# Re-timing of the sequence-mixer phase: slot positions of the per-batch pre, norm and post steps on ScalarE, VectorE and TensorE, and an earlier spread of C

A Trainium2 kernel in raw Bass, reviewed for correctness before it was run.

## The reference

~~~python
import numpy as np
import jax
import jax.numpy as jnp
def _softmax(x, axis=-1):
    return jax.nn.softmax(x, axis=axis)
def _gelu(x):
    return jax.nn.gelu(x, approximate=True)
def _silu(x):
    return jax.nn.silu(x)
def _sigmoid(x):
    return jax.nn.sigmoid(x)
def _layernorm(x, axis=-1, eps=1e-05):
    m = jnp.mean(x, axis=axis, keepdims=True)
    v = jnp.var(x, axis=axis, keepdims=True)
    return (x - m) / jnp.sqrt(v + eps)
def _scatter_add(tgt, idx, src, axis=0):
    return tgt.at[idx].add(src)
def _segment_sum(src, seg, n):
    return jax.ops.segment_sum(src, seg, n)
kernel_name = 'mk_sandwich_d1_jaxref_r8_9686e9'
def setup_inputs(seed: int=0):
    np.random.seed(seed)
    _w = jnp.asarray
    def _L0_attn_setup():
        import jax, jax.numpy as jnp
        import numpy as np
        from jax import lax
        D_MODEL = 128
        D_INNER = 256
        D_STATE = 16
        DT_RANK = 128
        K = 4
        EPS = 1e-05
        def _layer_norm(x, w, b):
            mu = jnp.mean(x, axis=-1, keepdims=True)
            var = jnp.mean(jnp.square(x - mu), axis=-1, keepdims=True)
            return (x - mu) * lax.rsqrt(var + EPS) * w + b
        def _causal_depthwise_conv(x, w, b):
            L = x.shape[1]
            xp = jnp.pad(x, ((0, 0), (K - 1, 0), (0, 0)))
            out = b
            for k in range(K):
                out = out + w[:, k] * xp[:, k:k + L, :]
            return out
        def _selective_scan(u, delta, A, B, C, D):
            deltaA = jnp.exp(jnp.einsum('bld,dn->bldn', delta, A))
            deltaBu = jnp.einsum('bld,bln,bld->bldn', delta, B, u)
            bsz, _, d, n = deltaA.shape
            def step(h, inp):
                dA, dBu, Ct = inp
                h = dA * h + dBu
                y = jnp.einsum('bdn,bn->bd', h, Ct)
                return (h, y)
            h0 = jnp.zeros((bsz, d, n), u.dtype)
            _, ys = lax.scan(step, h0, (deltaA.transpose(1, 0, 2, 3), deltaBu.transpose(1, 0, 2, 3), C.transpose(1, 0, 2)))
            y = ys.transpose(1, 0, 2)
            return y + u * D
        key = jax.random.key(seed)
        ks = jax.random.split(key, 12)
        x = jax.random.normal(ks[0], (2, 128, D_MODEL), dtype=jnp.float32)
        norm_w = jnp.ones((D_MODEL,), jnp.float32)
        norm_b = jnp.zeros((D_MODEL,), jnp.float32)
        in_proj_w = jax.random.normal(ks[1], (D_MODEL, 2 * D_INNER), jnp.float32) * D_MODEL ** (-0.5)
        conv_w = jax.random.normal(ks[2], (D_INNER, K), jnp.float32) * K ** (-0.5)
        conv_b = jnp.zeros((D_INNER,), jnp.float32)
        x_proj_w = jax.random.normal(ks[3], (D_INNER, DT_RANK + 2 * D_STATE), jnp.float32) * D_INNER ** (-0.5)
        dt_init_std = DT_RANK ** (-0.5)
        dt_proj_w = jax.random.uniform(ks[4], (DT_RANK, D_INNER), jnp.float32, -dt_init_std, dt_init_std)
        dt = jnp.exp(jax.random.uniform(ks[5], (D_INNER,), jnp.float32) * (np.log(0.1) - np.log(0.001)) + np.log(0.001))
        dt_proj_b = dt + jnp.log(-jnp.expm1(-dt))
        A_log = jax.random.normal(ks[6], (D_INNER, D_STATE), jnp.float32)
        D_param = jax.random.normal(ks[7], (D_INNER,), jnp.float32)
        out_proj_w = jax.random.normal(ks[8], (D_INNER, D_MODEL), jnp.float32) * D_INNER ** (-0.5)
        return dict(x=x, norm_w=norm_w, norm_b=norm_b, in_proj_w=in_proj_w, conv_w=conv_w, conv_b=conv_b, x_proj_w=x_proj_w, dt_proj_w=dt_proj_w, dt_proj_b=dt_proj_b, A_log=A_log, D_param=D_param, out_proj_w=out_proj_w)
    _L0_attn_in = _L0_attn_setup()
    def _L0_ffn_setup():
        import jax, jax.numpy as jnp
        import numpy as np
        E, H, I, TOP_K = (16, 128, 256, 4)
        ALPHA, LIMIT = (1.702, 7.0)
        BLK = 32
        FP4_LUT = jnp.array([0.0, 0.5, 1.0, 1.5, 2.0, 3.0, 4.0, 6.0, -0.0, -0.5, -1.0, -1.5, -2.0, -3.0, -4.0, -6.0], dtype=jnp.float32)
        def dequant_mxfp4(blocks, scales, in_dim):
            e, o, _ = blocks.shape
            lo = (blocks & 15).astype(jnp.int32)
            hi = (blocks >> 4).astype(jnp.int32)
            codes = jnp.stack([lo, hi], axis=-1).reshape(e, o, in_dim)
            vals = FP4_LUT[codes]
            scale = jnp.exp2(scales.astype(jnp.float32) - 127.0)
            w = vals.reshape(e, o, in_dim // BLK, BLK) * scale[..., None]
            return w.reshape(e, o, in_dim)
        def moe_forward(hidden_states, router_weight, router_bias, gate_proj_bias, up_proj_bias, down_proj_bias, gate_proj_blocks, gate_proj_scales, up_proj_blocks, up_proj_scales, down_proj_blocks, down_proj_scales):
            b, s, h = hidden_states.shape
            x = hidden_states.reshape(-1, h)
            t = x.shape[0]
            logits = x @ router_weight.T + router_bias
            top_v, top_i = jax.lax.top_k(logits, TOP_K)
            probs = jax.nn.softmax(top_v, axis=-1)
            routing = jnp.zeros((t, E), dtype=x.dtype).at[jnp.arange(t)[:, None], top_i].set(probs)
            wg = dequant_mxfp4(gate_proj_blocks, gate_proj_scales, h)
            wu = dequant_mxfp4(up_proj_blocks, up_proj_scales, h)
            wd = dequant_mxfp4(down_proj_blocks, down_proj_scales, I)
            gate = jnp.einsum('th,eih->eti', x, wg) + gate_proj_bias[:, None, :]
            up = jnp.einsum('th,eih->eti', x, wu) + up_proj_bias[:, None, :]
            gate = jnp.minimum(gate, LIMIT)
            up = jnp.clip(up, -LIMIT, LIMIT)
            glu = gate * jax.nn.sigmoid(gate * ALPHA)
            inter = (up + 1.0) * glu
            out_e = jnp.einsum('eti,ehi->eth', inter, wd) + down_proj_bias[:, None, :]
            out = jnp.einsum('eth,te->th', out_e, routing)
            return out.reshape(b, s, h)
        key = jax.random.key(seed)
        ks = jax.random.split(key, 10)
        inp = {'hidden_states': jax.random.normal(ks[0], (1, 128, H), dtype=jnp.float32), 'router_weight': jax.random.normal(ks[1], (E, H), dtype=jnp.float32) * 0.02, 'router_bias': jax.random.normal(ks[2], (E,), dtype=jnp.float32) * 0.02, 'gate_proj_bias': jax.random.normal(ks[3], (E, I), dtype=jnp.float32) * 0.02, 'up_proj_bias': jax.random.normal(ks[4], (E, I), dtype=jnp.float32) * 0.02, 'down_proj_bias': jax.random.normal(ks[5], (E, H), dtype=jnp.float32) * 0.02, 'gate_proj_blocks': jax.random.randint(ks[6], (E, I, H // 2), 0, 32, dtype=jnp.int32).astype(jnp.uint8), 'up_proj_blocks': jax.random.randint(ks[7], (E, I, H // 2), 0, 32, dtype=jnp.int32).astype(jnp.uint8), 'down_proj_blocks': jax.random.randint(ks[8], (E, H, I // 2), 0, 32, dtype=jnp.int32).astype(jnp.uint8), 'gate_proj_scales': jax.random.randint(jax.random.fold_in(key, 20), (E, I, H // BLK), 120, 128, dtype=jnp.int32).astype(jnp.uint8), 'up_proj_scales': jax.random.randint(jax.random.fold_in(key, 21), (E, I, H // BLK), 120, 128, dtype=jnp.int32).astype(jnp.uint8), 'down_proj_scales': jax.random.randint(jax.random.fold_in(key, 22), (E, H, I // BLK), 120, 128, dtype=jnp.int32).astype(jnp.uint8)}
        return inp
    _L0_ffn_in = _L0_ffn_setup()
    _d = {'L0_attn_x': _L0_attn_in['x'], 'L0_attn_norm_w': _L0_attn_in['norm_w'], 'L0_attn_norm_b': _L0_attn_in['norm_b'], 'L0_attn_in_proj_w': _L0_attn_in['in_proj_w'], 'L0_attn_conv_w': _L0_attn_in['conv_w'], 'L0_attn_conv_b': _L0_attn_in['conv_b'], 'L0_attn_x_proj_w': _L0_attn_in['x_proj_w'], 'L0_attn_dt_proj_w': _L0_attn_in['dt_proj_w'], 'L0_attn_dt_proj_b': _L0_attn_in['dt_proj_b'], 'L0_attn_A_log': _L0_attn_in['A_log'], 'L0_attn_D_param': _L0_attn_in['D_param'], 'L0_attn_out_proj_w': _L0_attn_in['out_proj_w'], 'L0_ffn_router_weight': _L0_ffn_in['router_weight'], 'L0_ffn_router_bias': _L0_ffn_in['router_bias'], 'L0_ffn_gate_proj_bias': _L0_ffn_in['gate_proj_bias'], 'L0_ffn_up_proj_bias': _L0_ffn_in['up_proj_bias'], 'L0_ffn_down_proj_bias': _L0_ffn_in['down_proj_bias'], 'L0_ffn_gate_proj_blocks': _L0_ffn_in['gate_proj_blocks'], 'L0_ffn_gate_proj_scales': _L0_ffn_in['gate_proj_scales'], 'L0_ffn_up_proj_blocks': _L0_ffn_in['up_proj_blocks'], 'L0_ffn_up_proj_scales': _L0_ffn_in['up_proj_scales'], 'L0_ffn_down_proj_blocks': _L0_ffn_in['down_proj_blocks'], 'L0_ffn_down_proj_scales': _L0_ffn_in['down_proj_scales']}
    _x0 = _d['L0_attn_x']
    _d['L0_attn_x'] = jax.random.normal(jax.random.fold_in(jax.random.key(seed), 1), (16, 512, 128), dtype=_x0.dtype)
    del _x0
    return _d
def reference(L0_attn_x, L0_attn_norm_w, L0_attn_norm_b, L0_attn_in_proj_w, L0_attn_conv_w, L0_attn_conv_b, L0_attn_x_proj_w, L0_attn_dt_proj_w, L0_attn_dt_proj_b, L0_attn_A_log, L0_attn_D_param, L0_attn_out_proj_w, L0_ffn_router_weight, L0_ffn_router_bias, L0_ffn_gate_proj_bias, L0_ffn_up_proj_bias, L0_ffn_down_proj_bias, L0_ffn_gate_proj_blocks, L0_ffn_gate_proj_scales, L0_ffn_up_proj_blocks, L0_ffn_up_proj_scales, L0_ffn_down_proj_blocks, L0_ffn_down_proj_scales):
    def _L0_attn_ref(x, norm_w, norm_b, in_proj_w, conv_w, conv_b, x_proj_w, dt_proj_w, dt_proj_b, A_log, D_param, out_proj_w):
        import jax, jax.numpy as jnp
        import numpy as np
        from jax import lax
        D_MODEL = 128
        D_INNER = 256
        D_STATE = 16
        DT_RANK = 128
        K = 4
        EPS = 1e-05
        def _layer_norm(x, w, b):
            mu = jnp.mean(x, axis=-1, keepdims=True)
            var = jnp.mean(jnp.square(x - mu), axis=-1, keepdims=True)
            return (x - mu) * lax.rsqrt(var + EPS) * w + b
        def _causal_depthwise_conv(x, w, b):
            L = x.shape[1]
            xp = jnp.pad(x, ((0, 0), (K - 1, 0), (0, 0)))
            out = b
            for k in range(K):
                out = out + w[:, k] * xp[:, k:k + L, :]
            return out
        def _selective_scan(u, delta, A, B, C, D):
            deltaA = jnp.exp(jnp.einsum('bld,dn->bldn', delta, A))
            deltaBu = jnp.einsum('bld,bln,bld->bldn', delta, B, u)
            bsz, _, d, n = deltaA.shape
            def step(h, inp):
                dA, dBu, Ct = inp
                h = dA * h + dBu
                y = jnp.einsum('bdn,bn->bd', h, Ct)
                return (h, y)
            h0 = jnp.zeros((bsz, d, n), u.dtype)
            _, ys = lax.scan(step, h0, (deltaA.transpose(1, 0, 2, 3), deltaBu.transpose(1, 0, 2, 3), C.transpose(1, 0, 2)))
            y = ys.transpose(1, 0, 2)
            return y + u * D
        residual = x
        h = _layer_norm(x, norm_w, norm_b)
        xr = h @ in_proj_w
        xs, res = (xr[..., :D_INNER], xr[..., D_INNER:])
        xs = _causal_depthwise_conv(xs, conv_w, conv_b)
        xs = jax.nn.silu(xs)
        A = -jnp.exp(A_log)
        xp = xs @ x_proj_w
        dr = xp[..., :DT_RANK]
        Bm = xp[..., DT_RANK:DT_RANK + D_STATE]
        Cm = xp[..., DT_RANK + D_STATE:]
        delta = jax.nn.softplus(dr @ dt_proj_w + dt_proj_b)
        y = _selective_scan(xs, delta, A, Bm, Cm, D_param)
        y = y * jax.nn.silu(res)
        return y @ out_proj_w + residual
    def _L0_ffn_ref(hidden_states, router_weight, router_bias, gate_proj_bias, up_proj_bias, down_proj_bias, gate_proj_blocks, gate_proj_scales, up_proj_blocks, up_proj_scales, down_proj_blocks, down_proj_scales):
        import jax, jax.numpy as jnp
        import numpy as np
        E, H, I, TOP_K = (16, 128, 256, 4)
        ALPHA, LIMIT = (1.702, 7.0)
        BLK = 32
        FP4_LUT = jnp.array([0.0, 0.5, 1.0, 1.5, 2.0, 3.0, 4.0, 6.0, -0.0, -0.5, -1.0, -1.5, -2.0, -3.0, -4.0, -6.0], dtype=jnp.float32)
        def dequant_mxfp4(blocks, scales, in_dim):
            e, o, _ = blocks.shape
            lo = (blocks & 15).astype(jnp.int32)
            hi = (blocks >> 4).astype(jnp.int32)
            codes = jnp.stack([lo, hi], axis=-1).reshape(e, o, in_dim)
            vals = FP4_LUT[codes]
            scale = jnp.exp2(scales.astype(jnp.float32) - 127.0)
            w = vals.reshape(e, o, in_dim // BLK, BLK) * scale[..., None]
            return w.reshape(e, o, in_dim)
        def moe_forward(hidden_states, router_weight, router_bias, gate_proj_bias, up_proj_bias, down_proj_bias, gate_proj_blocks, gate_proj_scales, up_proj_blocks, up_proj_scales, down_proj_blocks, down_proj_scales):
            b, s, h = hidden_states.shape
            x = hidden_states.reshape(-1, h)
            t = x.shape[0]
            logits = x @ router_weight.T + router_bias
            top_v, top_i = jax.lax.top_k(logits, TOP_K)
            probs = jax.nn.softmax(top_v, axis=-1)
            routing = jnp.zeros((t, E), dtype=x.dtype).at[jnp.arange(t)[:, None], top_i].set(probs)
            wg = dequant_mxfp4(gate_proj_blocks, gate_proj_scales, h)
            wu = dequant_mxfp4(up_proj_blocks, up_proj_scales, h)
            wd = dequant_mxfp4(down_proj_blocks, down_proj_scales, I)
            gate = jnp.einsum('th,eih->eti', x, wg) + gate_proj_bias[:, None, :]
            up = jnp.einsum('th,eih->eti', x, wu) + up_proj_bias[:, None, :]
            gate = jnp.minimum(gate, LIMIT)
            up = jnp.clip(up, -LIMIT, LIMIT)
            glu = gate * jax.nn.sigmoid(gate * ALPHA)
            inter = (up + 1.0) * glu
            out_e = jnp.einsum('eti,ehi->eth', inter, wd) + down_proj_bias[:, None, :]
            out = jnp.einsum('eth,te->th', out_e, routing)
            return out.reshape(b, s, h)
        return moe_forward(hidden_states, router_weight, router_bias, gate_proj_bias, up_proj_bias, down_proj_bias, gate_proj_blocks, gate_proj_scales, up_proj_blocks, up_proj_scales, down_proj_blocks, down_proj_scales)
    x = L0_attn_x
    x = x + _layernorm(_L0_attn_ref(_layernorm(x, axis=-1), L0_attn_norm_w, L0_attn_norm_b, L0_attn_in_proj_w, L0_attn_conv_w, L0_attn_conv_b, L0_attn_x_proj_w, L0_attn_dt_proj_w, L0_attn_dt_proj_b, L0_attn_A_log, L0_attn_D_param, L0_attn_out_proj_w), axis=-1)
    x = x + _layernorm(_L0_ffn_ref(_layernorm(x, axis=-1), L0_ffn_router_weight, L0_ffn_router_bias, L0_ffn_gate_proj_bias, L0_ffn_up_proj_bias, L0_ffn_down_proj_bias, L0_ffn_gate_proj_blocks, L0_ffn_gate_proj_scales, L0_ffn_up_proj_blocks, L0_ffn_up_proj_scales, L0_ffn_down_proj_blocks, L0_ffn_down_proj_scales), axis=-1)
    return x
_drawn_inputs = setup_inputs
def setup_inputs(seed=0):
    import zlib
    import numpy as np
    out = dict(_drawn_inputs(seed))
    spreads = {'L0_attn_norm_w': (1.0, 0.2), 'L0_attn_norm_b': (0.0, 0.1), 'L0_attn_conv_b': (0.0, 0.1)}
    factors = {'L0_ffn_gate_proj_bias': 37.09,
     'L0_ffn_up_proj_bias': 36.474,
     'L0_ffn_down_proj_bias': 64.0}
    for name, (base, spread) in spreads.items():
        noise = np.random.default_rng([zlib.crc32(name.encode()), seed]).standard_normal(out[name].shape)
        drawn = base * np.exp(spread * noise) if base else spread * noise
        out[name] = jnp.asarray(drawn.astype(out[name].dtype))
    for name, factor in factors.items():
        out[name] = (out[name] * factor).astype(out[name].dtype)
    return out
~~~

## The kernel before

This version passed the check below.

Parts that the change does not touch are left out, as marked.

~~~python
from contextlib import ExitStack
import concourse.bass as bass
from concourse import mybir
F32, BF16, I32, U32, U8 = (mybir.dt.float32, mybir.dt.bfloat16, mybir.dt.int32,
                           mybir.dt.uint32, mybir.dt.uint8)
ALU = mybir.AluOpType
ACT = mybir.ActivationFunctionType
AX = mybir.AxisListType
P = 128
NB, L, DM = 16, 512, 128
DI, NS, TAPS = 256, 16, 4
HALF = DI // P
JT = L // P
TOKENS = NB * L
NE, FI, TOPK = 16, 256, 4
FH = FI // P
EPS = 1e-5
GATE_MAX, SIG_SCALE = 7.0, 1.702
TILE = 256
REGION = TOKENS + TILE
NT = TOKENS * TOPK // TILE + NE
ROW = 3 * DM + 4
ID, WEIGHT = 3 * DM // 2, 3 * DM // 2 + 1
NO_TOKEN = 1 << 20
CHUNKS, CW = 12, 1024
LN_EPS_N = JT
def build(nc, x, norm_w, norm_b, in_w, conv_w, conv_b, xp_w, dt_w, dt_b, a_log, d_par, out_w,
          rt_w, rt_b, g_bias, u_bias, d_bias, g_blk, g_scl, u_blk, u_scl, d_blk, d_scl, out):
    rows_d = nc.dram_tensor("expert_rows", ((NE + 1) * REGION, ROW // 2), U32).ap()
    yk_d = nc.dram_tensor("expert_out", (TOKENS * TOPK, DM), F32).ap()
    x1_d = nc.dram_tensor("x_mid", (NB, L, DM), F32).ap()
    with ExitStack() as ctx:
        def sb(name, shape, dt=F32):
            return ctx.enter_context(nc.sbuf_tensor(name, shape, dt))
# ... lines 35 to 46 left out
def setup_phase(nc, keep, g_blk, g_scl, u_blk, u_scl, d_blk, d_scl, g_bias, u_bias, d_bias):
    ident, identb, w_all = keep["ident"], keep["identb"], keep["w_all"]
    with ExitStack() as ctx:
        def sb(name, shape, dt=F32):
            return ctx.enter_context(nc.sbuf_tensor(name, shape, dt))
        def sem(name):
            return ctx.enter_context(nc.semaphore(name))
        CB = CW // 2
# ... lines 55 to 66 left out
        wps = [ctx.enter_context(nc.psum_tensor(f"wps{i}", [P, CW], BF16)) for i in range(2)]
# ... lines 68 to 71 left out
        def _(sp):
            EC = NE // 4
# ... lines 74 to 112 left out
        STEPS = 11
# ... lines 114 to 189 left out
def mamba_phase(nc, keep, x, norm_w, norm_b, in_w, conv_w, conv_b, xp_w, dt_w, dt_b, a_log,
# ... lines 191 to 193 left out
    RING = 4
    AHEAD = 2
    LAG = 3
    with ExitStack() as ctx:
        def sb(name, shape, dt=F32):
            return ctx.enter_context(nc.sbuf_tensor(name, shape, dt))
        def bank(name):
            return ctx.enter_context(nc.psum_tensor(name, [P, 512], F32))
        def sem(name):
            return ctx.enter_context(nc.semaphore(name))
# ... lines 204 to 277 left out
        names = """w_in w_dve w_act w_pool xa_in xb_in x1_ready x1_out
            pre var_ready r1_ready q_ready r2_ready h_ready hT_ps hT_ready xs_ps xs_ready res_ps
            sres_ready silu_ready dr_ps bc_ps dr_ready hi_ready r_ready s_ready dt_ps z_ready
            ln_ready pre_act rs_act sp_pre delta_ready du_ready
# ... lines 282 to 286 left out
        S = {n: sem(n) for n in names}
        block = ctx.enter_context(nc.Block())
        PRE, POST, META = 6, 18, 9
        POST_ACT = 2
# ... lines 291 to 298 left out
        def early(b, k):
            return isinstance(b, int) and b < k
        def late(b, k):
            return isinstance(b, int) and b >= NB - k
        def following(b, p, n, k):
            if n + k < NS:
                return b, p, n + k
            return None if late(b, 1) else (b + 1, 1 - p, n + k - NS)
        NW = 16
# ... lines 308 to 347 left out
        def _(act):
# ... lines 349 to 368 left out
            def pre_xs(b, p, h):
                if h == 0 and not early(b, 1):
                    act.wait_ge(S["silu_ready"], b)
                act.wait_ge(S["xs_ps"], 2 * b + h + 1)
# ... lines 373 to 388 left out
            def pre_z(b, p, h):
                if h == 0 and not early(b, 1):
                    act.wait_ge(S["delta_ready"], b)
                act.wait_ge(S["dt_ps"], 2 * b + h + 1)
# ... lines 393 to 396 left out
                if not early(b, 1):
                    act.wait_ge(S["r_ready"], b)
                nc.scalar.activation(bcf[:], pP[0:96, :], ACT.Copy)
                nc.scalar.activation(bcs[:, p], pP[0:96, :], ACT.Copy
                                     ).then_inc(S["hi_ready"], 1)
            def pre_softplus(b, p):
                act.wait_ge(S["z_ready"], 2 * b + 2)
                nc.scalar.activation(az[:], zt[:], ACT.Abs).then_inc(S["pre_act"], 1)
                act.wait_ge(S["pre_act"], 2 * b + 1)
                nc.scalar.activation(az[:], az[:], ACT.Exp, scale=-1.0
                                     ).then_inc(S["pre_act"], 1)
            def pre_softplus_ln(b, p):
                act.wait_ge(S["pre_act"], 2 * b + 2)
                nc.scalar.activation(az[:], az[:], ACT.Ln, bias=one_col[:]
                                     ).then_inc(S["ln_ready"], 1)
            def decay(b, p, n):
                g = b * NS + n
                if n == 0:
                    act.wait_ge(S["delta_ready"], b + 1)
                if not early(g, RING):
                    act.wait_ge(S["h_done"], g - RING + 1)
                buf = dA[:, n % RING]
                nc.scalar.activation(buf[:, 0:L], delta[:, p, 0:L], ACT.Exp,
                                     scale=a_neg[:, 0, n:n + 1])
                nc.scalar.activation(buf[:, L + 1:], delta[:, p, L + 1:], ACT.Exp,
                                     scale=a_neg[:, 1, n:n + 1]).then_inc(S["da_ready"], 1)
            def copy_c(b, p, n):
                g = b * NS + n
                act.wait_ge(S["c_ps"], g + 1)
                if not early(g, RING):
                    act.wait_ge(S["hc_ready"], g - RING + 1)
                nc.scalar.activation(cs[:, n % RING], pC[n % 2][:], ACT.Copy
                                     ).then_inc(S["cs_ready"], 1)
            def post_rstd(b, ready, v, l, r, done, k):
                act.wait_ge(ready, b + 1)
                nc.scalar.activation(l[:], v[:, :, 1], ACT.Ln, bias=eps_col[:]
                                     ).then_inc(S["post_act"], 1)
                act.wait_ge(S["post_act"], POST_ACT * b + k)
                nc.scalar.activation(r[:], l[:], ACT.Exp, scale=-0.5).then_inc(done, 1)
            def post_xnT(b, p):
                act.wait_ge(S["xnT_ps"], b + 1)
                nc.scalar.activation(xnT[:], pQ[:], ACT.Copy).then_inc(S["xnT_ready"], 1)
            def post_hi(b, p):
                if not early(b, 1):
                    act.wait_ge(S["meta"], (b - 1) * META + 3)
                nc.scalar.activation(rows[:, p, :, 0:DM], xn[:], ACT.Copy
                                     ).then_inc(S["rhi_ready"], 1)
            def post_lg(b):
                act.wait_ge(S["lg_ps"], b + 1)
                if not early(b, 1):
                    act.wait_ge(S["m_ready"], b)
                nc.scalar.activation(lg[:].rearrange("p j e -> p (j e)"), pQ[:, 0:JT * NE],
                                     ACT.Copy).then_inc(S["lg_done"], 1)
            def post_rank(b):
                act.wait_ge(S["rk_ps"], b + 1)
                if not early(b, 1):
                    act.wait_ge(S["slots_ready"], b)
                nc.scalar.activation(rk[:], pQ[:, 0:(JT + 1) * NE], ACT.Copy
                                     ).then_inc(S["rk_done"], 1)
            def post_mid(b, p):
                act.wait_ge(S["rr_ready"], b + 1)
                nc.scalar.activation(rows[:, p, :, DM:2 * DM], rest[:], ACT.Copy
                                     ).then_inc(S["rmid_ready"], 1)
            def post_exp(b):
                act.wait_ge(S["d_ready"], b + 1)
                nc.scalar.activation(ex[:], dl[:], ACT.Exp).then_inc(S["ex_ready"], 1)
            def pre(b, p, slot):
                if slot == 0:
                    pre_hT(b, p)
                elif slot == 2:
                    pre_xs(b, p, 0)
                elif slot == 4:
                    pre_xs(b, p, 1)
                elif slot == 6:
                    pre_res(b, p, 0)
                    pre_res(b, p, 1)
                elif slot == 7:
                    pre_silu(b, p)
                elif slot == 9:
                    pre_dr(b, p)
                elif slot == 10:
                    pre_z(b, p, 0)
                    pre_z(b, p, 1)
                    pre_softplus(b, p)
                elif slot == 11:
                    pre_softplus_ln(b, p)
                    pre_bc(b, p)
            def norm(b, p, slot):
                if slot == 10:
                    pre_r1(b, p)
                elif slot == 12:
                    pre_r2(b, p)
            def post(b, p, slot):
                if slot == 7:
                    post_rstd(b, S["ov_ready"], mv2, lnv2, rr2, S["or_ready"], 1)
                elif slot == 9:
                    post_rstd(b, S["xv_ready"], mv3, lnv3, rr3, S["xr_ready"], 2)
                elif slot == 12:
                    post_xnT(b, p)
                    post_lg(b)
                    post_hi(b, p)
                elif slot == 14:
                    post_exp(b)
                    post_mid(b, p)
                    post_rank(b)
            def batch(b, p):
                for n in range(NS):
                    ahead = following(b, p, n, AHEAD)
                    if ahead:
                        decay(*ahead)
                    after = following(b, p, n, 1)
                    if after:
                        copy_c(*after)
                    if not early(b, 1):
                        post(b - 1, 1 - p, n)
                    if not late(b, 1):
                        pre(b + 1, 1 - p, n)
                    if not late(b, 2):
                        norm(b + 2, p, n)
            exp_ln_tables()
            act.wait_ge(S["w_in"], NW * 16)
            nc.scalar.activation(a_neg[:], a_neg[:], ACT.Exp).then_inc(S["w_act"], 1)
            act.wait_ge(S["w_pool"], 12)
            act.wait_ge(S["w_dve"], 7)
            for b in range(2):
                pre_r1(b, b)
                pre_r2(b, b)
            for slot in range(NS):
                pre(0, 0, slot)
            for n in range(AHEAD):
                decay(0, 0, n)
            copy_c(0, 0, 0)
            schedule(act, batch)
            for slot in range(NS):
                post(NB - 1, 1, slot)
        @block.gpsimd
        def _(pool):
            def scaled_state(b, n):
                g = b * NS + n
                pool.wait_ge(S["h_done"], g + 1)
                pool.wait_ge(S["cs_ready"], g + 1)
                if not early(g, RING):
                    pool.wait_ge(S["hc_used"], g - RING + 1)
                nc.gpsimd.tensor_tensor(
                    hc[:, n % RING].rearrange("p (h l) -> p h l", h=HALF),
                    hs[:, n % RING].rearrange("p (h l) -> p h l", h=HALF),
                    cs[:, n % RING].rearrange("p (o l) -> p o l", o=1).to_broadcast([P, HALF, L]),
                    ALU.mult).then_inc(S["hc_ready"], 1)
            def scatter(b, p, k, j):
                words = rows[:].bitcast(U32)[:, p]
                if j == 0:
                    if k == 0:
                        pool.wait_ge(S["rows_ready"], b + 1)
                        pool.wait_ge(S["slots_ready"], b + 1)
                        if not early(b, 1):
                            pool.wait_ge(S["meta"], b * META)
                        pool.sem_inc(S["passed"], 1)
                        nc.gpsimd.tensor_copy(words[:, :, ID], idb[:]).then_inc(S["meta"], 1)
                    else:
                        pool.wait_ge(S["sc_done"], b * 256 + 64 * k)
                        pool.sem_inc(S["passed"], 1)
                        nc.gpsimd.tensor_scalar(words[:, :, ID], words[:, :, ID], 1, None,
                                                ALU.add).then_inc(S["meta"], 1)
                    nc.gpsimd.tensor_copy(words[:, :, WEIGHT].bitcast(F32), wts[:, p, :, k]
                                          ).then_inc(S["meta"], 1)
                    pool.wait_ge(S["meta"], b * META + 2 * k + 2)
                    pool.sem_inc(S["passed"], 1)
                    if k == TOPK - 1:
                        nc.gpsimd.tensor_scalar(idb[:], idb[:], TOPK * L, None, ALU.add
                                                ).then_inc(S["meta"], 1)
                c = j * TOPK + k
                nc.gpsimd.indirect_dma_start(
# ... lines 569 to 599 left out
        def _(dve):
# ... lines 601 to 614 left out
            def pre_stats(b, p):
                dve.wait_ge(S["xa_in"], b * 16 + 16)
                if not early(b, 2):
                    dve.wait_ge(S["skip_ready"], b - 1)
                stats(xa, st, S["pre"], b * PRE)
                aggregate(mv[:, p], st, S["var_ready"])
            def pre_q(b, p):
                dve.wait_ge(S["r1_ready"], b + 1)
                nc.vector.tensor_tensor(qv[:], mv[:, p, :, 1], r1[:, p], ALU.mult
                                        ).then_inc(S["pre"], 1)
                dve.wait_ge(S["pre"], b * PRE + 5)
                nc.vector.tensor_tensor(qv[:], qv[:], r1[:, p], ALU.mult
                                        ).then_inc(S["q_ready"], 1)
            def pre_norm(b, p):
                dve.wait_ge(S["r2_ready"], b + 1)
                nc.vector.tensor_tensor(r12[:], r1[:, p], r2[:], ALU.mult
                                        ).then_inc(S["pre"], 1)
                dve.wait_ge(S["pre"], b * PRE + 6)
                if not early(b, 1):
                    dve.wait_ge(S["hT_ps"], b)
# ... lines 635 to 715 left out
                                        ).then_inc(S["rr_ready"], 1)
            def post_lo(b, p):
                dve.wait_ge(S["rmid_ready"], b + 1)
                nc.vector.tensor_tensor(rows[:, p, :, 2 * DM:3 * DM], rest[:],
                                        rows[:, p, :, DM:2 * DM], ALU.subtract
                                        ).then_inc(S["rows_ready"], 1)
            def post_top(b):
                dve.wait_ge(S["lg_done"], b + 1)
                dve.sem_inc(S["passed"], 1)
                for j in range(JT):
                    last = nc.vector.max(top[:, j], lg[:, j])
                last.then_inc(S["post"], 1)
                dve.wait_ge(S["post"], b * POST + 10)
                dve.sem_inc(S["passed"], 1)
                for j in range(JT):
                    last = nc.vector.max_index(topi[:, j], top[:, j], lg[:, j])
                last.then_inc(S["post"], 1)
                nc.vector.tensor_tensor(dl[:], top[:, :, 0:TOPK],
                                        top[:, :, 0:1].to_broadcast([P, JT, TOPK]), ALU.subtract
                                        ).then_inc(S["d_ready"], 1)
                dve.wait_ge(S["post"], b * POST + 11)
                nc.vector.tensor_copy(topf[:], topi[:, :, 0:TOPK]).then_inc(S["post"], 1)
                dve.wait_ge(S["post"], b * POST + 12)
                hotf = hot[:].rearrange("p j k e -> p (j k) e")
                nc.vector.tensor_tensor(
                    hotf, iota_e[:].rearrange("p (o e) -> p o e", o=1).to_broadcast(
                        [P, JT * TOPK, NE]),
                    topf[:].rearrange("p j (k o) -> p (j k) o", o=1).to_broadcast(
                        [P, JT * TOPK, NE]), ALU.is_equal).then_inc(S["post"], 1)
                dve.wait_ge(S["post"], b * POST + 13)
                with nc.allow_low_precision(reason="sums of at most one 1: exact in bf16"):
                    for j in range(JT):
                        last = nc.vector.tensor_reduce(picked[:, j],
                                                       hot[:, j].rearrange("p k e -> p e k"),
                                                       AX.X, ALU.add)
                last.then_inc(S["m_ready"], 1)
            def post_slots(b, p):
                dve.wait_ge(S["ex_ready"], b + 1)
                nc.vector.tensor_reduce(sm[:], ex[:], AX.X, ALU.add).then_inc(S["post"], 1)
                dve.wait_ge(S["post"], b * POST + 14)
                nc.vector.reciprocal(rc[:], sm[:]).then_inc(S["post"], 1)
                dve.wait_ge(S["post"], b * POST + 15)
                if not early(b, 1):
                    dve.wait_ge(S["meta"], (b - 1) * META + 3)
                nc.vector.tensor_tensor(
                    wts[:, p], ex[:],
                    rc[:].rearrange("p (j o) -> p j o", o=1).to_broadcast([P, JT, TOPK]),
                    ALU.mult)
                dve.wait_ge(S["rk_done"], b + 1)
                nc.vector.tensor_tensor(
                    pos[:], rk[:, 0:JT * NE].rearrange("p (j e) -> p j e", e=NE),
                    base[:].rearrange("p (o e) -> p o e", o=1).to_broadcast([P, JT, NE]),
                    ALU.add).then_inc(S["post"], 1)
                dve.wait_ge(S["post"], b * POST + 16)
                nc.vector.tensor_tensor(base[:], base[:], rk[:, JT * NE:], ALU.add)
                for j in range(JT):
                    last = nc.vector.tensor_tensor(
                        hp[:, j], hot[:, j],
                        pos[:, j:j + 1].to_broadcast([P, TOPK, NE]), ALU.mult)
                last.then_inc(S["post"], 1)
                dve.wait_ge(S["post"], b * POST + 17)
                nc.vector.tensor_reduce(slf[:], hp[:].rearrange("p j k e -> p (j k) e"), AX.X,
                                        ALU.add).then_inc(S["post"], 1)
                dve.wait_ge(S["post"], b * POST + 18)
                nc.vector.tensor_copy(slu[:, p], slf[:]).then_inc(S["slots_ready"], 1)
            def pre(b, p, slot):
                if slot == 12:
                    pre_delta(b, p)
                elif slot == 14:
                    pre_split(b, p)
            def norm(b, p, slot):
                if slot == 9:
                    pre_stats(b, p)
                elif slot == 11:
                    pre_q(b, p)
                elif slot == 14:
                    pre_norm(b, p)
            def post(b, p, slot):
                if slot == 2:
                    post_y(b, p)
                elif slot == 6:
                    post_o(b)
                elif slot == 8:
                    post_x1(b)
                elif slot == 10:
                    post_xn(b)
                elif slot == 13:
                    post_top(b)
                    post_rest(b, p)
                elif slot == 15:
                    post_lo(b, p)
                    post_slots(b, p)
            def batch(b, p):
                for n in range(NS):
                    after = following(b, p, n, 1)
                    if after:
                        drive(*after)
                    scan(b, n)
                    if n == 9:
                        skip(b, p)
                    if not late(b, 1):
                        pre(b + 1, 1 - p, n)
                    if not late(b, 2):
                        norm(b + 2, p, n)
                    if not early(b, 1):
                        post(b - 1, 1 - p, n)
            dve.wait_ge(S["w_in"], NW * 16)
            dve.wait_ge(S["w_act"], 1)
            nc.vector.tensor_scalar(a_neg[:], a_neg[:], -1.0, None, ALU.mult
                                    ).then_inc(S["w_dve"], 1)
            for k in range(TAPS):
                nc.vector.tensor_tensor(wc[:, k], wx[:, 0:DI], cw[:, :, k], ALU.mult
                                        ).then_inc(S["w_dve"], 1)
            for h in range(HALF):
                nc.vector.tensor_copy(
                    xpw3[:, h], xpw[:, h:h + 1, P:].to_broadcast([P, 3, 2 * NS])
                    ).then_inc(S["w_dve"], 1)
            dve.wait_ge(S["w_pool"], 12)
            for b in range(2):
                for slot in range(NS):
                    norm(b, b, slot)
            for slot in range(NS):
                pre(0, 0, slot)
            drive(0, 0, 0)
            schedule(dve, batch)
            for slot in range(NS):
                post(NB - 1, 1, slot)
        @block.tensor
        def _(pe):
            mm = nc.tensor.matmul
            def pre_hT(b, p):
                pe.wait_ge(S["h_ready"], b + 1)
                if not early(b, 1):
                    pe.wait_ge(S["hi_ready"], b)
                for j in range(JT):
                    last = nc.tensor.transpose(pP[:, j * P:(j + 1) * P], hn[:, j, :], ident[:])
                last.then_inc(S["hT_ps"], 1)
            def pre_in(b, p, h, taps):
                if taps[0] == 0:
                    if h == 0:
                        pe.wait_ge(S["hT_ready"], b + 1)
                    else:
                        pe.wait_ge(S["xs_ready"], 2 * b + 1)
                for k in taps:
                    last = mm(pP[:], wc[:, k, h * P:(h + 1) * P], hT[:, k:k + L],
                              start=(k == 0), stop=(k == TAPS - 1))
                if taps[-1] == TAPS - 1:
                    last.then_inc(S["xs_ps"], 1)
            def pre_res(b, p, h):
                if h == 0:
                    pe.wait_ge(S["xs_ready"], 2 * b + 2)
                else:
                    pe.wait_ge(S["sres_ready"], 2 * b + 1)
                mm(pP[:], wx[:, DI + h * P:DI + (h + 1) * P], hT[:, TAPS - 1:], start=True,
                   stop=True).then_inc(S["res_ps"], 1)
            def pre_dr(b, p):
# ... lines 872 to 886 left out
                    last = mm(pP[0:96, :], xpw3[:, h].rearrange("p t n -> p (t n)"),
                              xs[:, p, h], start=(h == 0), stop=(h == HALF - 1))
                last.then_inc(S["bc_ps"], 1)
            def spread_b(b, p, n):
                g = b * NS + n
                if n == 0:
                    pe.wait_ge(S["s_ready"], b + 1)
                if not early(g, 2):
                    pe.wait_ge(S["dbu_ready"], g - 1)
                mm(pB[n % 2][:], sel[:, n, :], bcs[:, p], start=True, stop=True
                   ).then_inc(S["b_ps"], 1)
            def spread_c(b, p, n):
                g = b * NS + n
                if not early(g, 2):
                    pe.wait_ge(S["cs_ready"], g - 1)
                mm(pC[n % 2][:], sel[:, NS + n, :], bcs[:, p], start=True, stop=True
                   ).then_inc(S["c_ps"], 1)
            def gather_state(b, n, h):
                g = b * NS + n
                if h == 0:
                    pe.wait_ge(S["hc_ready"], g + 1)
                    if n == 0 and not early(b, 1):
                        pe.wait_ge(S["y_evac"], b)
                last = mm(pY[h][:], ident[:], hc[:, n % RING, h * L:(h + 1) * L],
                          start=(n == 0), stop=(n == NS - 1))
                if h == HALF - 1:
                    last.then_inc(S["hc_used"], 1)
            def post_out(b):
                pe.wait_ge(S["y3_ready"], b + 1)
                if not early(b, 1):
                    pe.wait_ge(S["rk_done"], b)
                for j in range(JT):
                    for h in range(HALF):
                        last = mm(pQ[:, j * DM:(j + 1) * DM],
                                  y2[:, h * L + j * P:h * L + (j + 1) * P], ow[:, h],
                                  start=(h == 0), stop=(h == HALF - 1))
                last.then_inc(S["op_ps"], 1)
            def post_xnT(b):
                pe.wait_ge(S["xn_ready"], b + 1)
                pe.wait_ge(S["o_ready"], b + 1)
                for j in range(JT):
                    last = nc.tensor.transpose(pQ[:, j * P:(j + 1) * P], xn[:, j, :], ident[:])
                last.then_inc(S["xnT_ps"], 1)
            def post_logits(b):
                pe.wait_ge(S["xnT_ready"], b + 1)
                for j in range(JT):
                    mm(pQ[:, j * NE:(j + 1) * NE], xnT[:, j * P:(j + 1) * P], rtw[:],
                       start=True, stop=False)
                    last = mm(pQ[:, j * NE:(j + 1) * NE], keep["ones_row"][:], rtb[:],
                              start=False, stop=True)
                last.then_inc(S["lg_ps"], 1)
            def post_rank(b):
                pe.wait_ge(S["m_ready"], b + 1)
                pe.wait_ge(S["lg_done"], b + 1)
                for j in range(JT):
                    for i in range(j + 1):
                        mm(pQ[:, j * NE:(j + 1) * NE], (tri if i == j else onesb)[:],
                           picked[:, i], start=(i == 0), stop=(i == j))
                for i in range(JT):
                    last = mm(pQ[:, JT * NE:(JT + 1) * NE], onesb[:], picked[:, i],
                              start=(i == 0), stop=(i == JT - 1))
                last.then_inc(S["rk_ps"], 1)
            def first_of(b, p, slot, pre, post):
                if pre and slot == 0:
                    pre_hT(b + 1, 1 - p)
                elif pre and slot == 1:
                    pre_in(b + 1, 1 - p, 0, (0, 1))
                elif pre and slot == 2:
                    pre_in(b + 1, 1 - p, 0, (2, 3))
                elif pre and slot == 3:
                    pre_in(b + 1, 1 - p, 1, (0, 1))
                elif pre and slot == 4:
                    pre_in(b + 1, 1 - p, 1, (2, 3))
                elif post and slot == 5:
                    post_out(b - 1)
                elif pre and slot == 6:
                    pre_res(b + 1, 1 - p, 0)
                elif pre and slot == 9:
                    pre_dr(b + 1, 1 - p)
                elif pre and slot == 10:
                    pre_dt(b + 1, 1 - p, 0)
                elif pre and slot == 11:
                    pre_bc(b + 1, 1 - p)
                elif post and slot == 12:
                    post_xnT(b - 1)
            def second_of(b, p, slot, pre, post):
                if pre and slot == 6:
                    pre_res(b + 1, 1 - p, 1)
                elif pre and slot == 10:
                    pre_dt(b + 1, 1 - p, 1)
                elif post and slot == 12:
                    post_logits(b - 1)
                elif post and slot == 14:
                    post_rank(b - 1)
            def batch(b, p):
                pre, post = not late(b, 1), not early(b, 1)
                for n in range(NS):
                    after, second = following(b, p, n, 1), following(b, p, n, 2)
                    if second:
                        spread_b(*second)
                    if n >= LAG:
                        first_of(b, p, n, pre, post)
                    before = (b, n - LAG) if n >= LAG else (b - 1, NS + n - LAG)
                    if n >= LAG or post:
                        gather_state(*before, 0)
                    if after:
                        spread_c(*after)
                    if n >= LAG or post:
                        gather_state(*before, 1)
                    if n < LAG:
                        first_of(b, p, n, pre, post)
                    second_of(b, p, n, pre, post)
            pe.wait_ge(S["w_dve"], 7)
            pe.wait_ge(S["w_pool"], 12)
            for slot in range(NS):
                first_of(-1, 1, slot, True, False)
                second_of(-1, 1, slot, True, False)
            spread_b(0, 0, 0)
            spread_b(0, 0, 1)
            spread_c(0, 0, 0)
            schedule(pe, batch)
            for n in range(NS - LAG, NS):
                for h in range(HALF):
                    gather_state(NB - 1, n, h)
            for slot in range(NS):
                first_of(NB, 0, slot, False, True)
                second_of(NB, 0, slot, False, True)
def expert_phase(nc, keep, rows_d, yk_d):
    identb, w_all = keep["identb"], keep["w_all"]
    RING = 4
    with ExitStack() as ctx:
        def sb(name, shape, dt=F32):
            return ctx.enter_context(nc.sbuf_tensor(name, shape, dt))
        def bank(name, dt=F32):
            return ctx.enter_context(nc.psum_tensor(name, [P, 2048 // (4 if dt == F32 else 2)],
                                                    dt))
        def sem(name):
            return ctx.enter_context(nc.semaphore(name))
        cnt = sb("cnt", [1, NE])
        cnti = sb("cnti", [1, NE], I32)
        ntile = sb("ntile", [1, NE])
        cum = sb("cum", [1, NE])
        ones_e = sb("ones_e", [1, NE])
        first = sb("first", [1, NE])
        ti = sb("ti", [1, NT])
        cmp = sb("cmp", [1, NT, NE])
        ef = sb("ef", [1, NT])
        valid = sb("valid", [1, NT])
        rowf = sb("rowf", [1, NT])
        tab_e = sb("tab_e", [1, NT], I32)
        tab_r = sb("tab_r", [1, NT], I32)
        endi = sb("endi", [1, NE], I32)
        pad = sb("pad", [P, 2, ROW], BF16)
        xr = sb("xr", [P, RING, 2, ROW], BF16)
        xT = sb("xT", [P, 2, 3 * TILE], BF16)
        gt = sb("gt", [P, 2, FH * TILE])
        sg = sb("sg", [P, 2, FH * TILE])
        ut = sb("ut", [P, 2, FH * TILE])
        it = sb("it", [P, 2, FH * TILE])
        yo = sb("yo", [P, 2, 2, DM])
        wd32 = sb("wd32", [P, NE * FH * DM])
        pX = [bank(f"pX{i}", BF16) for i in range(2)]
        pG = [bank(f"pG{i}") for i in range(2)]
        pU = [bank(f"pU{i}") for i in range(2)]
        pO = [bank(f"pO{i}") for i in range(2)]
        wd_ready = sem("wd_ready")
        padded, pad_made, t_link, table_ready, xT_ps, xT_ready, g_ps, u_ps = (
            sem(n) for n in ("padded", "pad_made", "t_link", "table_ready", "xT_ps", "xT_ready",
                             "g_ps", "u_ps"))
        g_ready, u_ready, sg_ready, glu_ready, it_ready, o_ps, y_ready, e_passed = (
            sem(n) for n in ("g_ready", "u_ready", "sg_ready", "glu_ready", "it_ready", "o_ps",
                             "y_ready", "e_passed"))
        rows_in = [sem(f"rows_in{r}") for r in range(RING)]
        y_out = [sem(f"y_out{q}") for q in range(2)]
        block = ctx.enter_context(nc.Block())
        def schedule(eng, tile):
            for t in range(RING):
                tile(t, t)
            with eng.Fori(1, NT // RING - 1) as i:
                for u in range(RING):
                    tile(i * RING + u, u)
            for t in range(NT - RING, NT):
                tile(t, t % RING)
        def early(t, k):
            return isinstance(t, int) and t < k
        def scattered(t, u):
            if isinstance(t, int):
                return 32 * (t // 2 + 1)
            return (t - u % 2) * 16 + 32
        @block.sync
        def _(sp):
            def tile(t, u):
# ... lines 1079 to 1118 left out
        def _(act):
# ... lines 1120 to 1132 left out
            def tile(t, u):
# ... lines 1134 to 1137 left out
                nc.scalar.activation(sg[:, q], gt[:, q], ACT.Sigmoid, scale=SIG_SCALE
                                     ).then_inc(sg_ready, 1)
                if not (isinstance(t, int) and t == NT - 1):
                    evac_x(t + 1, 1 - q)
                if not early(t, 1):
# ... lines 1143 to 1218 left out
        def _(pe):
# ... lines 1220 to 1259 left out
            def tile(t, u):
                q = u % 2
                gate_up(t, q)
                if not (isinstance(t, int) and t == NT - 1):
                    r = (u + 1) % RING
                    turns = (16 * ((t + 1) // RING + 1) if isinstance(t, int)
# ... lines 1266 to 1274 left out
def combine_phase(nc, keep, yk_d, x1_d, out):
    with ExitStack() as ctx:
        def sb(name, shape, dt=F32):
            return ctx.enter_context(nc.sbuf_tensor(name, shape, dt))
        def sem(name):
            return ctx.enter_context(nc.semaphore(name))
        SETS = 4
# ... lines 1282 to 1304 left out
        def early(c, k):
            return isinstance(c, int) and c < k
        def arrived(c, u):
            return (16 * (c // SETS + 1) if isinstance(c, int)
# ... lines 1309 to 1388 left out
_INS = ['L0_attn_x', 'L0_attn_norm_w', 'L0_attn_norm_b', 'L0_attn_in_proj_w', 'L0_attn_conv_w',
# ... lines 1390 to 1395 left out
_OUTS = [((NB, L, DM), 'float32')]
def kernel(**inputs):
# ... lines 1398 to 1403 left out
    for name in _INS:
# ... lines 1405 to 1408 left out
        args.append(nc.dram_tensor(f"in_{name}_dram", a.shape, _mybir.dt.from_np(a.dtype),
                                   kind="ExternalInput").ap())
    for i, (shape, dtype) in enumerate(_OUTS):
        dt = _mybir.dt.from_np(_np.dtype(dtype))
        args.append(nc.dram_tensor(f"out_{i}_dram", shape, dt, kind="ExternalOutput").ap())
# ... lines 1414 to 1417 left out
~~~

## The change

The mixer phase software-pipelines up to four batches over sixteen scan steps per engine. The change moves producers and consumers to slots that leave slack between engines, so that no in-order queue waits at its head. The post chain (out-projection, two layer norms, transpose, logits) starts a slot earlier, the norm of the batch after next starts a slot later, and the high-part copy of the routed rows goes ahead of the transpose evacuation. C is spread two steps ahead like B, so its ScalarE copy finds its PSUM bank already filled.

~~~diff
--- before.py
+++ after.py
@@ -464,9 +464,9 @@
                 if slot == 0:
                     pre_hT(b, p)
                 elif slot == 2:
                     pre_xs(b, p, 0)
-                elif slot == 4:
+                elif slot == 5:
                     pre_xs(b, p, 1)
                 elif slot == 6:
                     pre_res(b, p, 0)
                     pre_res(b, p, 1)
@@ -481,21 +481,22 @@
                 elif slot == 11:
                     pre_softplus_ln(b, p)
                     pre_bc(b, p)
             def norm(b, p, slot):
-                if slot == 10:
+                if slot == 11:
                     pre_r1(b, p)
-                elif slot == 12:
+                elif slot == 13:
                     pre_r2(b, p)
             def post(b, p, slot):
-                if slot == 7:
+                if slot == 6:
                     post_rstd(b, S["ov_ready"], mv2, lnv2, rr2, S["or_ready"], 1)
-                elif slot == 9:
+                elif slot == 8:
                     post_rstd(b, S["xv_ready"], mv3, lnv3, rr3, S["xr_ready"], 2)
+                elif slot == 11:
+                    post_hi(b, p)
+                    post_xnT(b, p)
                 elif slot == 12:
-                    post_xnT(b, p)
                     post_lg(b)
-                    post_hi(b, p)
                 elif slot == 14:
                     post_exp(b)
                     post_mid(b, p)
                     post_rank(b)
@@ -783,22 +784,22 @@
                     pre_delta(b, p)
                 elif slot == 14:
                     pre_split(b, p)
             def norm(b, p, slot):
-                if slot == 9:
+                if slot == 10:
                     pre_stats(b, p)
-                elif slot == 11:
+                elif slot == 12:
                     pre_q(b, p)
                 elif slot == 14:
                     pre_norm(b, p)
             def post(b, p, slot):
                 if slot == 2:
                     post_y(b, p)
-                elif slot == 6:
+                elif slot == 5:
                     post_o(b)
-                elif slot == 8:
+                elif slot == 7:
                     post_x1(b)
-                elif slot == 10:
+                elif slot == 9:
                     post_xn(b)
                 elif slot == 13:
                     post_top(b)
                     post_rest(b, p)
@@ -954,12 +955,12 @@
                 elif pre and slot == 2:
                     pre_in(b + 1, 1 - p, 0, (2, 3))
                 elif pre and slot == 3:
                     pre_in(b + 1, 1 - p, 1, (0, 1))
-                elif pre and slot == 4:
+                elif post and slot == 4:
+                    post_out(b - 1)
+                elif pre and slot == 5:
                     pre_in(b + 1, 1 - p, 1, (2, 3))
-                elif post and slot == 5:
-                    post_out(b - 1)
                 elif pre and slot == 6:
                     pre_res(b + 1, 1 - p, 0)
                 elif pre and slot == 9:
                     pre_dr(b + 1, 1 - p)
@@ -967,31 +968,31 @@
                     pre_dt(b + 1, 1 - p, 0)
                 elif pre and slot == 11:
                     pre_bc(b + 1, 1 - p)
                 elif post and slot == 12:
-                    post_xnT(b - 1)
+                    post_logits(b - 1)
             def second_of(b, p, slot, pre, post):
                 if pre and slot == 6:
                     pre_res(b + 1, 1 - p, 1)
                 elif pre and slot == 10:
                     pre_dt(b + 1, 1 - p, 1)
-                elif post and slot == 12:
-                    post_logits(b - 1)
+                elif post and slot == 11:
+                    post_xnT(b - 1)
                 elif post and slot == 14:
                     post_rank(b - 1)
             def batch(b, p):
                 pre, post = not late(b, 1), not early(b, 1)
                 for n in range(NS):
-                    after, second = following(b, p, n, 1), following(b, p, n, 2)
+                    second = following(b, p, n, 2)
                     if second:
                         spread_b(*second)
                     if n >= LAG:
                         first_of(b, p, n, pre, post)
                     before = (b, n - LAG) if n >= LAG else (b - 1, NS + n - LAG)
                     if n >= LAG or post:
                         gather_state(*before, 0)
-                    if after:
-                        spread_c(*after)
+                    if second:
+                        spread_c(*second)
                     if n >= LAG or post:
                         gather_state(*before, 1)
                     if n < LAG:
                         first_of(b, p, n, pre, post)
@@ -1003,8 +1004,9 @@
                 second_of(-1, 1, slot, True, False)
             spread_b(0, 0, 0)
             spread_b(0, 0, 1)
             spread_c(0, 0, 0)
+            spread_c(0, 0, 1)
             schedule(pe, batch)
             for n in range(NS - LAG, NS):
                 for h in range(HALF):
                     gather_state(NB - 1, n, h)
~~~

## The check

The check is the build for the chip, then a run in the instruction-level simulator with its race detector on. The run must end, and the outputs must be finite and agree with the reference within bounds. The ways it can end:

A. it passes
B. a data race: two accesses to the same memory (SBUF, PSUM or DRAM) that nothing orders, a PSUM bank conflict among them
C. a semaphore race: a wait that different increments can meet, or an increment or clear that is not ordered with a wait and can change what the wait sees
D. deadlock or hang: instructions wait on each other for ever, whether the build finds the cycle, the simulator stops, or the run times out
E. NaN or inf turns up in an output or on the way
F. wrong values: finite, but they differ from the reference by more than the check allows
G. a read of memory that was never written or still holds another tile's data, or an access out of bounds
H. the build refuses the kernel: no space, an operand or instruction that the hardware rules do not allow, or a check of the builder such as low-precision accumulation
I. the chip stops the program with an error

## The review, before the run

**`xn`, the place that deserves least trust.** VectorE writes it in `post_xn`, now slot 9. TensorE reads it in `post_xnT` after `pe.wait_ge(S["xn_ready"], b + 1)`. ScalarE reads it in `post_hi`: `nc.scalar.activation(rows[:, p, :, 0:DM], xn[:], ACT.Copy`.

The only wait inside `post_hi` is `act.wait_ge(S["meta"], (b - 1) * META + 3)`. It protects `rows[:, p]` from scatters of an older batch, and it is skipped for b = 0. Before the change, `post_xnT` ran first, and its `act.wait_ge(S["xnT_ps"], b + 1)` covered `xn` indirectly: `xnT_ps` follows the transposes, which follow `xn_ready`. Slot 11 now runs `post_hi(b, p)` and then `post_xnT(b, p)`, so that cover arrives one instruction too late.

Other edges that could still order the read, taking post(0) inside batch 1, ScalarE step 11:
- `decay` for n = 13 waits for `h_done` of scan 9. VectorE issues scan 9 before the slot-9 `post`, so this says nothing about `post_xn`.
- `copy_c` for n = 12 needs `hc_ready` of state 8, and `c_ps` of 12, which TensorE now issues in step 10. TensorE's `spread_b` there needs `dbu_ready` through 10, and `drive` for 10 starts VectorE step 9, again ahead of `post_xn`.
- `post_rstd` in slot 8 waits for `xv_ready` and produces `xr_ready`, the input of the final norm. It lies upstream of `xn`.
- `pre_r1` would wait for `var_ready` from VectorE slot 10, but `norm` runs after `post` in the same step.
- `pre_z` waits for `delta_ready` of an earlier batch.

None of these follows the write. The tail is plainer: `for slot in range(NS): post(NB - 1, 1, slot)` has no decay or copy between slots 8 and 11. ScalarE issues the second `post_rstd` and goes to `post_hi`, while VectorE has yet to act on `xr_ready`. The copy can take the previous batch's `xn`. This is an unordered cross-engine read and write of SBUF, and a race detector should report it even where timing hides it.

**pC.** `spread_c(g)` waits for `cs_ready` ≥ g − 1, so copy g − 2 has released `pC[n % 2]`. At TensorE step n that is copy n, made in ScalarE step n − 1. Safe. Matmul count: 2 up front, 16 per batch, 14 in the last, 256 in all, matching 256 copies.

**bcs across the batch edge.** C for n = 0 goes out at step 14 after `spread_b` for n = 0, which waits for `s_ready`. Safe.

**pQ.** `post_out` waits for `rk_done`, `post_xnT` for `o_ready`, `post_logits` for `xnT_ready`, `post_rank` for `lg_done`. The order on TensorE remains 4, 11, 12, 14. Safe.

**pP.** The second half's taps (0, 1) run in slot 3 and (2, 3) in slot 5. The `post_out` between them writes another bank, so its `start` cannot clear the open group's bits; the Trainium skill's PSUM page limits that clear to one bank. Safe.

**Deadlock.** Out-projection runs VectorE 2, TensorE 4, VectorE 5; rstd runs ScalarE 6, VectorE 7, ScalarE 8, VectorE 9. The transpose is at the end of TensorE 11, ScalarE 11, then TensorE 12. Norm runs 10, 11, 12, 13, 14. TensorE step 11 needs ScalarE only through step 10, so no cycle appears.

**Counted semaphores.** `post`, `post_act` and `pre` keep their order per engine, so 18, 2 and 6 per batch still hold.

**Shapes, dtypes, space, numerics.** No instruction or buffer changes.

A stale read of `xn` could also surface as wrong values, but the detector should speak first.

Chances: A 5%, B 86%, C 2%, D 2%, E 1%, F 2%, G 1%, H 1%, I 0%.

Forecast: B.

## The result

The version failed with a data race.

~~~text
RaceCondition: Single-core race (core 0)
READ(xn) without proper synchronization with prior op WRITE(xn) which is DVE instruction #286, but this READ is only synchronized with DVE instructions through #281.
Prior Instruction I-2789 : DVE TensorScalarPtr wait:S[xr_ready]>=1 out=[dt.float32@xn_set:[[512, 128], [1, 128]]] in=[dt.float32@x1s_set:[[512, 128], [1, 128]], dt.float32@mv3_set:[[8, 128], [1, 1]], dt.float32@rr3_set:[[4, 128], [1, 1]]] op0=AluOpType.subtract reverse0=False op1=AluOpType.mult reverse1=False apply_transpose=False is_tensor_scalar_addr=False is_scalar_tensor_tensor=False is_tensor_tensor_scan=False negate_second_output=False 
Current Instruction I-670 : ACT Activation out=[dt.bfloat16@rows_set:[[3104, 128], [388, 4], [1, 128]]] in=[dt.float32@xn_set:[[512, 128], [1, 512]], 0, 1, 0] func=ActivationFunctionType.Copy  update:S[rhi_ready]++1
~~~

## The repair

A later version passed the same check. Against the failing version:

~~~diff
--- before.py
+++ after.py
@@ -431,18 +431,19 @@
                 act.wait_ge(ready, b + 1)
                 nc.scalar.activation(l[:], v[:, :, 1], ACT.Ln, bias=eps_col[:]
                                      ).then_inc(S["post_act"], 1)
                 act.wait_ge(S["post_act"], POST_ACT * b + k)
                 nc.scalar.activation(r[:], l[:], ACT.Exp, scale=-0.5).then_inc(done, 1)
             def post_xnT(b, p):
                 act.wait_ge(S["xnT_ps"], b + 1)
                 nc.scalar.activation(xnT[:], pQ[:], ACT.Copy).then_inc(S["xnT_ready"], 1)
             def post_hi(b, p):
+                act.wait_ge(S["xn_ready"], b + 1)
                 if not early(b, 1):
                     act.wait_ge(S["meta"], (b - 1) * META + 3)
                 nc.scalar.activation(rows[:, p, :, 0:DM], xn[:], ACT.Copy
                                      ).then_inc(S["rhi_ready"], 1)
             def post_lg(b):
                 act.wait_ge(S["lg_ps"], b + 1)
                 if not early(b, 1):
                     act.wait_ge(S["m_ready"], b)
                 nc.scalar.activation(lg[:].rearrange("p j e -> p (j e)"), pQ[:, 0:JT * NE],
~~~

## Why

**The fault.** VectorE writes `xn` in `post_xn`, which the change puts in slot 9. ScalarE reads `xn` in `post_hi`: `nc.scalar.activation(rows[:, p, :, 0:DM], xn[:], ACT.Copy`. The only wait inside `post_hi` is `act.wait_ge(S["meta"], (b - 1) * META + 3)`. That wait protects `rows` from older scatters and is skipped for the first batch. It says nothing about `xn`.

Before the change, `post_hi` was the last of three calls in slot 12, behind `post_xnT` and `post_lg`. `post_xnT` begins with `act.wait_ge(S["xnT_ps"], b + 1)`. TensorE raises `xnT_ps` after its transposes, and those follow `pe.wait_ge(S["xn_ready"], b + 1)`. So `post_hi` was ordered after the write only through the waits of other steps. The change runs `post_hi(b, p)` first and `post_xnT(b, p)` second in slot 11, so the cover comes one instruction too late.

**The message.** The prior instruction is the VectorE subtract-and-multiply into `xn` that carries `wait:S[xr_ready]>=1`. `post_rstd` raises `xr_ready` once per batch, so a value of 1 belongs to batch 0. The reader writes `rows`, reads all 512 columns of `xn`, raises `rhi_ready` and shows no wait. That is `post_hi` for batch 0, where the `meta` wait is skipped.

Batch 0's post steps run inside batch 1. In step 11 ScalarE first issues `decay` for n = 13, where g = 29, and waits for `h_done` ≥ 26. That covers scan 9 of batch 1. In VectorE's step 9 the order is `drive`, the scan, `skip(b, p)`, then `post`. Through this edge ScalarE's knowledge of VectorE stops short of `post_xn`.

The tool says the same: synchronized through #281, while the write is #286. #281 may be the end of scan 9 with `skip` between, but those bodies are left out, so this is not settled.

**The repair.** Its single line, `act.wait_ge(S["xn_ready"], b + 1)`, stands at the head of `post_hi`. It uses the semaphore and threshold on which TensorE already waits for the same data. ScalarE now cannot issue the copy before `post_xn` has signalled for that batch. This is a cure, since the missing edge now exists at every call, including the tail.

Everything else in the change stays in the passing version. The new slots for norm, post and the out-projection, the split around `post_out` and the earlier `spread_c` are therefore not at fault. Putting `post_hi` after `post_xnT` within slot 11 should also restore the order; not run.

**Not settled.** The run stopped at its first report, so the same gap in later batches and in the tail was not shown. Since the tool calls the write prior, the values in that run may have been right.

## On a chip

The fault can do harm on a chip: the Trainium skill's architecture overview says engines run in parallel, synchronise only through semaphores, and that unsynchronised access to the same memory is a real hazard. A late VectorE would let ScalarE copy old or never-written `xn` into `rows`. How often that happens depends on timing, and no run on a chip is shown.

## The review in hindsight

The review named the buffer, both accesses and the cause, and forecast B. The deciding step was to ask what ordered `post_hi` before the change: "its `act.wait_ge(S["xnT_ps"], b + 1)` covered `xn` indirectly". From there it saw that swapping the two calls removed the cover.

It then took batch 0 in step 11 as its worked case, which is the case the tool reported. It found that `decay` reaches only scan 9, ahead of `post_xn`; the tool's gap between #281 and #286 agrees with this.

One small flaw: the list of other edges was not complete. The `z_ready` wait in `pre_softplus`, among others, was not traced, so for that case "None of these follows the write" did not close the matter. The argument about the tail did not need the list. The message shows that no omitted wait covered the write either.

## What to carry to other kernels

When calls within one engine's queue are reordered, list for each moved call the buffers it reads and writes and find the wait that orders each access. If that wait sits in a step that the call now runs ahead of, the cover is lost unless another wait or an explicit drain supplies it. A wait inside the call that guards its output buffer need not guard its input. Distance in slots between engines is not an order; look for a wait, direct or through other engines, on a semaphore that the completion of the write, or of a later compute instruction of the writing engine, raises.
